# A change to a kernel

A Trainium2 kernel in raw Bass. Each change is traced through the code before it is run; then its result is given, and at the end why.

## The inputs

From the reference program:

~~~python
kernel_name = 'mk_xattn_ffn_d1_seqx_r4_3c2c3c'
~~~

The reference program's inputs, by name, type and shape:

~~~text
x: float32 [16, 256, 256]
ctx_1024: float32 [16, 256, 256]
L0_xattn_ifgate_w: float32 [16, 768]
L0_xattn_ifgate_b: float32 [16]
L0_xattn_outnorm_w: float32 [256]
L0_ffn_w1_w: float32 [1024, 256]
L0_ffn_w1_s: float32 [1024]
L0_ffn_w2_w: float32 [1024, 256]
L0_ffn_w2_s: float32 [1024]
L0_ffn_h1_w: float32 [1024, 1024]
L0_ffn_h1_s: float32 [1024]
L0_ffn_h2_w: float32 [1024, 1024]
L0_ffn_h2_s: float32 [1024]
L0_ffn_w3_w: float32 [256, 1024]
L0_ffn_w3_s: float32 [256]
~~~

## The kernel

This version passes the check below. Parts that the changes do not touch are left out, as marked.

~~~python
from contextlib import ExitStack
import numpy as np
import concourse.bass as bass
from concourse import mybir
ALU = mybir.AluOpType
ACT = mybir.ActivationFunctionType
AX = mybir.AxisListType
F32 = mybir.dt.float32
F32R = mybir.dt.float32r
BF16 = mybir.dt.bfloat16
I32 = mybir.dt.int32
P = 128
BATCH, SEQ, DIM = 16, 256, 256
HEADS, DH = 8, 32
HID = 1024
TILES = SEQ // P
CH = DIM // P
KH = HID // P
ROWGRP = P // DH
DV = DH + 1
CAP = 15.0
SCORE_SCALE = float(1.0 / np.sqrt(DH))
BACKEND_EPS, RMS_EPS, LN_EPS = 5e-05, 1e-06, 1e-05
MASKED = 1e30
RSQRT_SEED = 0x5F3759DF
W = 2
PAIRS = BATCH // W
NT = W * SEQ
Q = W * TILES
BH = W * HEADS
UNIT = 1024
N_W1 = CH * HID // UNIT
UNIT_W1, UNIT_W2 = 0, N_W1
UNIT_H1 = 2 * N_W1
UNIT_H2 = UNIT_H1 + KH
UNIT_W3 = UNIT_H2 + KH
UNITS = UNIT_W3 + KH * DIM // UNIT
COLS = UNITS * UNIT
LOADS = ((0, 2), (0, 2), (1, 2), (1, 2), (1, 1), (1, 3), (2, 4), (2, 4), (3, 2))
LAYERS = 4
GELU = 4
STAGE = 4
RAW = 4
ROW_G, ROW_FLOOR, ROW_CHUNK = 0, 32, 64
ROWS = ROW_CHUNK + BH
GATE_COLS = ROW_FLOOR + BH
ROW_LOW = 64
SPLIT_COLS = ROW_LOW + GATE_COLS
SPLIT_WIDTH = SPLIT_COLS + HEADS
COMPARED_BEFORE_LAST = 6
RSQRT_STEPS = 11
NORM_STEPS = 3 + RSQRT_STEPS
MIX_STEPS = 8 + RSQRT_STEPS + 1
GATE_STEPS = 3
SCAN_STEPS = 6
RESIDUAL_STEPS = 3
MASK_STEPS = W * CH
EXP_STEPS = W * CH
SMAT_STEPS = W * ROWGRP
def build(nc, x, ctx_tok, ctx_t, gate_w, gate_b, outnorm_w, w_cols, scales, w3_s, out):
    with ExitStack() as stack:
        def sb(name, shape, dt=F32):
            return stack.enter_context(nc.sbuf_tensor(name, shape, dt))
        def sem(name):
            return stack.enter_context(nc.semaphore(name))
        x1_kept = nc.dram_tensor("x1_kept", [PAIRS, P, Q, DIM], F32, kind="Internal").ap()
        m_rows = nc.dram_tensor("m_rows", [BH, SEQ], F32, kind="Internal").ap()
        wgt = sb("wgt", [P, COLS], F32R)
        h_hi = [sb(f"h_hi{n}", [P, KH, NT], F32R) for n in range(2)]
        h_lo = [sb(f"h_lo{n}", [P, KH, NT], F32R) for n in range(2)]
        z2_hi, z2_lo = h_hi[1][:, 0:CH], h_lo[1][:, 0:CH]
        keys_hi, keys_lo = h_hi[0][:, 4:4 + CH], h_lo[0][:, 4:4 + CH]
        normed_hi, normed_lo = h_hi[0][:, 6:6 + CH], h_lo[0][:, 6:6 + CH]
        decay = sb("decay", [P, BH * SEQ])
        stage = decay
        h_sq = decay[:, 0:Q * DIM]
        work = sb("work", [P, GELU, NT])
        xs = [sb(f"xs{n}", [P, Q, DIM]) for n in range(2)]
        z = sb("z", [P, Q, DIM])
        zT_buf = sb("zT", [P, CH, NT])
        ctxT_buf = sb("ctxT", [P, CH, NT])
        v_aug = sb("v_aug", [P, Q, HEADS, DV])
        rows = sb("rows", [ROWS, SEQ])
        state = sb("state", [P, W * HEADS * DV])
        num = sb("num", [P, Q * HEADS * DV])
        cols = sb("cols", [P, TILES, ROWS])
        e_cols = sb("e_cols", [P, TILES, 2, BH])
        floor = sb("floor", [P, W, TILES, HEADS])
        k_wt = num[:, 0:W * HEADS * DH].rearrange("p (b h d) -> p b h d", b=W, d=DH)
        heads = num[:].rearrange("p (n e) -> p n e", e=DV)
        gw_in = num[:, 512:512 + 3 * CH * 2 * HEADS].rearrange("p (c g) -> p c g", g=2 * HEADS)
        gw = num[:, 608:608 + 2 * CH * 2 * HEADS].rearrange("p (c g) -> p c g", g=2 * HEADS)
        z2 = num[:, 0:Q * DIM].rearrange("p (q d) -> p q d", q=Q)
        y_tmp = num[:, 0:Q * DIM].rearrange("p (b n) -> p b n", b=W)
        w3s_b = sb("w3s_b", [P, DIM])
        gw_plain = w3s_b[:].rearrange("p (c g) -> p c g", g=2 * ROW_FLOOR)
        gain_b = sb("gain_b", [P, DIM])
        ident = sb("ident", [P, P])
        future = sb("future", [P, P])
        head_mask = sb("head_mask", [P, CH, ROWGRP, DV])
        gw_split = sb("gw_split", [P, 2 * CH, SPLIT_WIDTH], F32R)
        scl = sb("scl", [P, 4, KH])
        gb_in = sb("gb_in", [GATE_COLS, 1])
        gb = sb("gb", [GATE_COLS, 1])
        stats = sb("stats", [P, Q, 6])
        mv = sb("mv", [P, Q, 2])
        nw = sb("nw", [P, 4, Q])
        rms = sb("rms", [P, 4, Q * HEADS])
        den = sb("den", [P, 2, Q * HEADS])
        inexact = sb("inexact", [P, UNITS])
        inexact_sum = sb("inexact_sum", [P, 1])
        general = sb("general", [1, 1], I32)
        ones = sb("ones", [P, 1])
        ps_f = stack.enter_context(nc.psum_tensor("ps_f", [P, 4, NT], F32))
        ps_a = stack.enter_context(nc.psum_tensor("ps_a", [P, 4, NT], F32))
        s_alone = sem("s_alone")
        s_gb0 = sem("s_gb0")
        s_cleared = sem("s_cleared")
        s_const = sem("s_const")
        s_scl = sem("s_scl")
        s_w3s = sem("s_w3s")
        s_gain = sem("s_gain")
        s_gw = sem("s_gw")
        s_gw_plain = sem("s_gw_plain")
        s_spread = sem("s_spread")
        s_gw_clear = sem("s_gw_clear")
        s_gw_whole = sem("s_gw_whole")
        s_gw_split = sem("s_gw_split")
        s_lead = sem("s_lead")
        s_x_first = [sem(f"s_x_first{n}") for n in range(Q)]
        s_var = sem("s_var")
        s_log = sem("s_log")
        s_root = sem("s_root")
        s_z_first = sem("s_z_first")
        s_zT_first = sem("s_zT_first")
        s_zTe_first = sem("s_zTe_first")
        s_near_first = sem("s_near_first")
        s_z2_first = sem("s_z2_first")
        s_z2T_first = sem("s_z2T_first")
        s_z2hi_first = sem("s_z2hi_first")
        s_z2lo_first = sem("s_z2lo_first")
        s_gb = sem("s_gb")
        s_ident = sem("s_ident")
        s_wgt = [sem(f"s_wgt{n}") for n in range(LAYERS)]
        s_raw = [sem(f"s_raw{n}") for n in range(RAW)]
        s_inexact = sem("s_inexact")
        s_inexact_sum = sem("s_inexact_sum")
        s_inexact_all = sem("s_inexact_all")
        s_general = sem("s_general")
        s_unit = [sem(f"s_unit{n}") for n in range(STAGE)]
        s_x1in = sem("s_x1in")
        s_zin = sem("s_zin")
        s_xin = [sem(f"s_xin{n}") for n in range(2)]
        s_ctxT = [sem(f"s_ctxT{n}") for n in range(2)]
        s_v = sem("s_v")
        s_norm1 = sem("s_norm1")
        s_z = sem("s_z")
        s_zT = sem("s_zT")
        s_zTe = sem("s_zTe")
        s_keys_hi = sem("s_keys_hi")
        s_keys_lo = sem("s_keys_lo")
        s_zhi = sem("s_zhi")
        s_zlo = sem("s_zlo")
        s_gate = sem("s_gate")
        s_gate_low = sem("s_gate_low")
        s_gate_sum = sem("s_gate_sum")
        s_gact = sem("s_gact")
        s_scan = sem("s_scan")
        s_mst = sem("s_mst")
        s_mall = [sem(f"s_mall{n}") for n in range(W)]
        s_colT = sem("s_colT")
        s_cols = sem("s_cols")
        s_ecols = sem("s_ecols")
        s_floor = sem("s_floor")
        s_mask = sem("s_mask")
        s_exp = sem("s_exp")
        s_qk = sem("s_qk")
        s_smat = sem("s_smat")
        s_kwt = sem("s_kwt")
        s_st = sem("s_st")
        s_state = sem("s_state")
        s_pv = sem("s_pv")
        s_farmm = sem("s_farmm")
        s_far = sem("s_far")
        s_near = sem("s_near")
        s_num = sem("s_num")
        s_mix = sem("s_mix")
        s_resid = sem("s_resid")
        s_x1kept = sem("s_x1kept")
        s_norm2 = sem("s_norm2")
        s_z2 = sem("s_z2")
        s_z2T = sem("s_z2T")
        s_z2hi = sem("s_z2hi")
        s_z2lo = sem("s_z2lo")
        s_ab = sem("s_ab")
        s_silu = sem("s_silu")
        s_hf = sem("s_hf")
        s_hi1 = sem("s_hi1")
        s_lo1 = sem("s_lo1")
        s_mm = sem("s_mm")
        s_gelu = sem("s_gelu")
        s_hi = sem("s_hi")
        s_lo = sem("s_lo")
        s_ymm = sem("s_ymm")
        s_ysc = sem("s_ysc")
        s_y = sem("s_y")
        s_out = sem("s_out")
        s_tail_scaled = sem("s_tail_scaled")
        s_tail_y = sem("s_tail_y")
        s_tail_out = [sem(f"s_tail_out{n}") for n in range(Q - 1)]
        def first(j):
            return isinstance(j, int) and j == 0
        def zT(j):
            return work[:, 0:CH] if first(j) else zT_buf[:]
        def ctxT(j):
            return work[:, CH:2 * CH] if first(j) else ctxT_buf[:]
        def plain(j):
            return j < W
        gate_low = decay[0:GATE_COLS, Q * DIM:Q * DIM + SEQ]
        gate_sum = decay[0:GATE_COLS, Q * DIM + SEQ:Q * DIM + 2 * SEQ]
        f_row = state[0:BH, 0:SEQ]
        m_row = state[0:BH, SEQ:2 * SEQ]
        gate_out = ps_a[:, 2, 0:SEQ]
        rows_out = ps_a[:, 2, SEQ:SEQ + TILES * ROWS]
        FIRST_WEIGHED = (2, 3, 0, 1)
        LEAD_REDUCED = 10
        def x_landed(j):
            return s_xin[j % 2], 16 * (j // 2 + j % 2)
        def spread_out(h):
            return ps_f[:, h // 2, h % 2 * SEQ:(h % 2 + 1) * SEQ]
        def score_out(j, b, rowgrp):
            return ps_f[:, rowgrp] if first(j) and b else ps_a[:, rowgrp]
        def value_out(j, b, t):
            if first(j):
                return (ps_f if b else ps_a)[:, 2 + t, 0:HEADS * DV]
            return ps_a[:, 2 + b, 0:HEADS * DV]
        def resident(i):
            return xs[i % 2] if isinstance(i, int) else xs[0]
        def turn_of(i):
            return 2 * i % 4 if isinstance(i, int) else 0
        def reuse(eng, semaphore, value):
            if not (isinstance(value, int) and value <= 0):
                eng.wait_ge(semaphore, value)
        def score_tiles(b):
            return decay[:, b * HEADS * SEQ:(b + 1) * HEADS * SEQ].rearrange("p (c r n) -> p c r n", c=CH, r=ROWGRP)
        def decay_of(b, h, t):
            at = ((b * HEADS + h) * TILES + t) * P
            return decay[:, at:at + P]
        ORDER = [u for n in range(N_W1) for u in (UNIT_W1 + n, UNIT_W2 + n)] + list(range(UNIT_H1, UNITS))
        PER_SLOT = [len(range(n, UNITS, STAGE)) for n in range(STAGE)]
        def weights_in(eng, layer):
            eng.wait_ge(s_wgt[layer], 16 * sum(n == layer for n, _ in LOADS))
        def unit_landed(i, u):
            q = ORDER.index(u)
            return s_unit[q % STAGE], 16 * (PER_SLOT[q % STAGE] * i + q // STAGE + 1)
        def if_general(eng, path):
            eng.wait_ge(s_general, 1)
            with eng.If(eng.value_load(general[0:1, 0:1]) != 0):
                with eng.Fori(0, PAIRS) as i:
                    path(i)
        block = stack.enter_context(nc.Block())
        def raw(n):
            return decay[:, n % RAW * UNIT:(n % RAW + 1) * UNIT]
        def marks(n):
            return z[:].rearrange("p q d -> p (q d)")[:, n % 2 * UNIT // 2:(n % 2 + 1) * UNIT // 2].bitcast(BF16)
        @block.sync
        def _(sp):
            def load_z(j):
                sp.wait_ge(s_zT, j)
                sp.dma_start(z[:], x[j]).then_inc(s_zin, 16)
            def load_ctxT(j):
                reuse(sp, s_qk, W * j if j > 1 else 0)
                sp.dma_start(ctxT(j), ctx_t[j]).then_inc(s_ctxT[j % 2], 16)
            def load_v(j):
                reuse(sp, s_pv, Q * j)
                reuse(sp, s_kwt, j)
                sp.dma_start(v_aug[:], ctx_tok[j]).then_inc(s_v, 16)
            def load_x(j):
                reuse(sp, s_out, 16 * (j - 1))
                sp.dma_start(xs[j % 2][:], x[j]).then_inc(s_xin[j % 2], 16)
            def keep_rows(j):
                sp.wait_ge(s_scan, SCAN_STEPS * j + 3)
                for b in range(W):
                    reuse(sp, s_mall[b], 16 * (j - 1))
                sp.dma_start(m_rows, m_row).then_inc(s_mst, 16)
            def spread_max(j):
                sp.wait_ge(s_mst, 16 * j)
                sp.wait_ge(s_pv, Q * j)
                if j == 1:
                    sp.wait_ge(s_lead, LEAD_REDUCED)
                else:
                    sp.wait_ge(s_mix, MIX_STEPS * (j - 2) + 5)
                for b in range(W):
                    part = slice(b * HEADS, (b + 1) * HEADS)
                    sp.dma_start(decay[:, b * HEADS * SEQ:(b + 1) * HEADS * SEQ].rearrange("p (h t) -> p h t", h=HEADS),
                                 m_rows[part].rearrange("(o h) t -> o h t", o=1).to_broadcast([P, HEADS, SEQ]))\
                      .then_inc(s_mall[b], 16)
            def keep_x1(j):
                sp.wait_ge(s_resid, RESIDUAL_STEPS * (j + 1))
                sp.dma_start(x1_kept[j], xs[j % 2][:]).then_inc(s_x1kept, 16)
            def store(i):
                sp.wait_ge(s_y, W * (i + 1))
                sp.dma_start(out[i], xs[i % 2][:]).then_inc(s_out, 16)
            def store_last(i):
                for q in range(Q):
                    b, t = q // TILES, q % TILES
                    if t:
                        sp.wait_ge(s_y, W * i + b + 1)
                    else:
                        sp.wait_ge(s_tail_y, b + 1)
                    sp.dma_start(out[i][:, q], xs[i % 2][:, q]).then_inc(s_out if q == Q - 1 else s_tail_out[q], 16)
            def load_raw(n):
                if n < RAW:
                    sp.wait_ge(s_mix, MIX_STEPS * (PAIRS - 1))
                else:
                    sp.wait_ge(s_inexact, n - RAW + 1)
                sp.dma_start(raw(n), w_cols[:, n * UNIT:(n + 1) * UNIT]).then_inc(s_raw[n % RAW], 16)
# ... lines 318 to 382 left out
            def load_weights(loads):
                for n in loads:
                    layer, units = LOADS[n]
                    start = sum(u for _, u in LOADS[:n]) * UNIT
                    part = slice(start, start + units * UNIT)
                    pool.dma_start(wgt[:, part], w_cols[:, part]).then_inc(s_wgt[layer], 16)
            def place_gate_weights():
                pool.wait_ge(s_gw, 16)
                pool.wait_ge(s_gw_plain, 1)
                dst = gw_plain.rearrange("p c (k e) -> p c k e", k=2)[:, :, :, HEADS:2 * HEADS]
                src = gw_in.rearrange("p c (k g) -> p c k g", k=2)
                pool.tensor_copy(dst[:, 0:CH], src[:, 0:CH]).then_inc(s_gw_plain, 1)
                pool.tensor_tensor(dst[:, CH:2 * CH], src[:, CH:2 * CH], src[:, 2 * CH:3 * CH], ALU.add).then_inc(s_gw_plain, 1)
# ... lines 396 to 410 left out
            def weigh_keys(j):
                pool.wait_ge(s_ecols, j + 1)
                pool.wait_ge(s_v, 16 * j + 16)
                reuse(pool, s_z2T, j)
                for b in range(W):
                    w = e_cols[:, 0, 1, b * HEADS:(b + 1) * HEADS].rearrange("p (h o) -> p h o", o=1).to_broadcast([P, HEADS, DH])
                    last = pool.tensor_tensor(k_wt[:, b], v_aug[:, b * TILES, :, 0:DH], w, ALU.mult)
                last.then_inc(s_kwt, 1)
            def split_keys_low(j):
                pool.wait_ge(s_keys_hi, j - W + 1)
                pool.tensor_tensor(keys_lo, ctxT(j), keys_hi.bitcast(F32), ALU.subtract).then_inc(s_keys_lo, 1)
            def split_normed_low(j):
                pool.wait_ge(s_zhi, j - W + 1)
                pool.tensor_tensor(normed_lo, zT(j), normed_hi.bitcast(F32), ALU.subtract).then_inc(s_zlo, 1)
# ... lines 425 to 453 left out
            def general_path(i):
                pool.sem_inc(s_alone, 1)
# ... lines 456 to 458 left out
            def split_keys(j):
                act.wait_ge(s_ctxT[j % 2], 16 * (j // 2) + 16)
                reuse(act, s_gate, j)
                if j >= 2:
                    act.wait_ge(s_mm, 2 * KH * (j - 2) + KH)
                act.activation(keys_hi, ctxT(j), ACT.Copy).then_inc(s_keys_hi, 1)
# ... lines 465 to 480 left out
            def take_gate_low(j):
                act.wait_ge(s_gate, j + 1)
                act.activation(gate_low, gate_out[ROW_LOW:SPLIT_COLS], ACT.Copy).then_inc(s_gate_low, 1)
            def soft_cap(j):
                if plain(j):
                    act.wait_ge(s_gate, j + 1)
                else:
                    act.wait_ge(s_gate_sum, j - W + 1)
                act.activation(rows[0:GATE_COLS], gate_out[0:GATE_COLS] if plain(j) else gate_sum, ACT.Tanh, bias=gb[:], scale=1.0 / CAP).then_inc(s_gact, 1)
            def softplus(j):
                act.preload_act_table_set("natural_log_exp_and_others")
                act.wait_ge(s_gact, GATE_STEPS * j + 1)
                if j >= 2:
                    act.wait_ge(s_num, j)
                if j == 1:
                    act.wait_ge(s_num, 1)
                act.activation(f_row, rows[ROW_FLOOR:GATE_COLS], ACT.Exp, scale=-CAP).then_inc(s_gact, 1)
                act.wait_ge(s_gact, GATE_STEPS * j + 2)
                act.activation(f_row, f_row, ACT.Ln, bias=1.0).then_inc(s_gact, 1)
            def take_cols(j):
                act.wait_ge(s_colT, j + 1)
                reuse(act, s_mask, MASK_STEPS * j)
                act.activation(cols[:].rearrange("p t r -> p (t r)"), rows_out, ACT.Copy)\
                   .then_inc(s_cols, 1)
            def decay_cols(j):
                act.wait_ge(s_cols, j + 1)
                reuse(act, s_num, j)
                for k, r0 in enumerate((ROW_FLOOR, ROW_CHUNK)):
                    last = act.activation(e_cols[:, :, k, :], cols[:, :, r0:r0 + BH], ACT.Exp)
                last.then_inc(s_ecols, 1)
            def decays(j, b):
                for n in range(CH * b, CH * (b + 1)):
                    act.wait_ge(s_mask, MASK_STEPS * j + n + 1)
                    part = decay[:, n * ROWGRP * SEQ:(n + 1) * ROWGRP * SEQ]
                    act.activation(part, part, ACT.Exp, scale=-1.0).then_inc(s_exp, 1)
            def take_near(j):
                dst = num[:].rearrange("p (b t e) -> p b t e", b=W, t=TILES)[:, :, 0]
                if first(j):
                    act.wait_ge(s_gw_split, 4)
                    act.wait_ge(s_pv, TILES)
                    act.activation(dst[:, 0], value_out(j, 0, 0), ACT.Copy).then_inc(s_near_first, 1)
                    act.wait_ge(s_pv, Q)
                    act.activation(dst[:, 1], value_out(j, 1, 0), ACT.Copy).then_inc(s_near, 1)
                    return
                act.wait_ge(s_pv, Q * j + W)
                act.activation(dst, ps_a[:, 2:4, 0:HEADS * DV], ACT.Copy).then_inc(s_near, 1)
            def root(n, logs, v, y):
                act.wait_ge(s_var, n + 1)
                act.activation(logs, v, ACT.Ln).then_inc(s_log, 1)
                act.wait_ge(s_log, n + 1)
                act.activation(y, logs, ACT.Exp, scale=-0.5).then_inc(s_root, 1)
            def take_z2T(j):
                if first(j):
                    act.wait_ge(s_z2T_first, 1)
                    act.activation(z2_hi[:, 0], ps_a[:, 0], ACT.Copy).then_inc(s_z2hi_first, 1)
                    act.wait_ge(s_z2T, 1)
                    act.activation(z2_hi[:, 1], ps_a[:, 1], ACT.Copy).then_inc(s_z2hi, 1)
                    return
                act.wait_ge(s_z2T, j + 1)
                act.activation(z2_hi, ps_a[:, 0:CH], ACT.Copy).then_inc(s_z2hi, 1)
            def silu(i, m):
                bank = (turn_of(i) + 2 * m) % 4
                act.wait_ge(s_ab, KH * i + m + 1)
                act.activation(work[:, m % 2], ps_f[:, bank], ACT.Silu, scale=scl[:, 0, m:m + 1]).then_inc(s_silu, 1)
            def hi_1(i, m):
                act.wait_ge(s_hf, KH * i + m + 1)
                act.activation(h_hi[0][:, m], work[:, 2 + m % 2], ACT.Copy).then_inc(s_hi1, 1)
# ... lines 548 to 617 left out
            def general_path(i):
                take_z2T(PAIRS + i)
                batch(PAIRS + i, False, False)
            if_general(act, general_path)
        @block.vector
        def _(dve):
            count = {}
            def link(chain, base, ins):
                count[chain] = count.get(chain, 0) + 1
                ins.then_inc(chain, 1)
                dve.wait_ge(chain, base + count[chain])
            def rsqrt(chain, base, tile, n):
                v, half, prod, y = (tile[:, k, 0:n] for k in range(4))
                link(chain, base, dve.tensor_scalar(half.bitcast(I32), v.bitcast(I32), 1, None, ALU.logical_shift_right))
                link(chain, base, dve.tensor_scalar(y.bitcast(I32), half.bitcast(I32), -1.0, float(RSQRT_SEED), ALU.mult, ALU.add))
                for _ in range(3):
                    link(chain, base, dve.tensor_tensor(prod, y, y, ALU.mult))
                    link(chain, base, dve.scalar_tensor_tensor(prod, prod, -0.5, v, ALU.mult, ALU.mult))
                    link(chain, base, dve.scalar_tensor_tensor(y, prod, 1.5, y, ALU.add, ALU.mult))
            def newton(tile, n):
                v, half, prod, y = (tile[:, k, 0:n] for k in range(4))
                link(s_lead, 0, dve.tensor_tensor(prod, y, y, ALU.mult))
                link(s_lead, 0, dve.scalar_tensor_tensor(prod, prod, -0.5, v, ALU.mult, ALU.mult))
                link(s_lead, 0, dve.scalar_tensor_tensor(y, prod, 1.5, y, ALU.add, ALU.mult))
            def first_norm_stats(src, landed):
                for q in range(Q):
                    if landed:
                        dve.wait_ge(s_x_first[q], 16)
                    last = dve.bn_stats(stats[:, q], src[:, q])
                link(s_lead, 0, last)
                for q in range(Q):
                    last = dve.bn_aggr(mv[:, q], stats[:, q])
                link(s_lead, 0, last)
                dve.tensor_scalar(nw[:, 0, 0:Q], mv[:, :, 1], LN_EPS, None, ALU.add).then_inc(s_var, 1)
            def first_norm_apply(root, src, dst, done):
                dve.wait_ge(s_root, root + 1)
                newton(nw, Q)
                for q in range(Q):
                    dve.tensor_scalar(dst[:, q], src[:, q], mv[:, q, 0:1], nw[:, 3, q:q + 1], ALU.subtract, ALU.mult).then_inc(done, 1)
                dve.wait_ge(done, Q)
# ... lines 658 to 669 left out
            def norm_rsqrt(chain, j):
                rsqrt(chain, NORM_STEPS * j - NORM_STEPS, nw, Q)
                assert count[chain] == NORM_STEPS
            def norm_apply(j, src, dst, done):
                for q in range(Q):
                    last = dve.tensor_scalar(dst[:, q], src[:, q], mv[:, q, 0:1], nw[:, 3, q:q + 1], ALU.subtract, ALU.mult)
                last.then_inc(done, 1)
                dve.wait_ge(done, j)
            def norm_1_stats(j):
                if plain(j):
                    dve.wait_ge(*x_landed(j))
                else:
                    dve.wait_ge(s_zin, 16 * (j - W) + 16)
                norm_stats(s_norm1, j, xs[j] if plain(j) else z)
            def norm_1_apply(j):
                if plain(j):
                    dve.wait_ge(s_zT, j)
                norm_apply(j, xs[j] if plain(j) else z, z, s_z)
            def norm_2_stats(j, src):
                norm_stats(s_norm2, j, src)
            def norm_2_apply(j, src):
                norm_apply(j, src, z2, s_z2)
            def add_gate_low(j):
                dve.wait_ge(s_gate_low, j - W + 1)
                dve.tensor_tensor(gate_sum, gate_out[0:GATE_COLS], gate_low, ALU.add).then_inc(s_gate_sum, 1)
            def scan_f(j):
                dve.wait_ge(s_gact, GATE_STEPS * j + GATE_STEPS)
                n = SCAN_STEPS * j
                f = f_row
                dve.tensor_tensor_scan(f, f, f, 0.0, ALU.add, ALU.max).then_inc(s_scan, 1)
            def shift_g(j):
                n = SCAN_STEPS * j
                f = f_row
                dve.wait_ge(s_scan, n + 1)
                g = rows[ROW_G:ROW_G + BH]
                dve.scalar_tensor_tensor(g, g, CAP, f, ALU.mult, ALU.add).then_inc(s_scan, 1)
                dve.wait_ge(s_scan, n + 2)
            def scan_m(j):
                running_max(j)
                offsets(j)
            def running_max(j):
                n = SCAN_STEPS * j
                f, m = f_row, m_row
                g = rows[ROW_G:ROW_G + BH]
                reuse(dve, s_mst, 16 * (j - 1))
                dve.tensor_tensor_scan(m, g, g, -MASKED, ALU.max, ALU.max).then_inc(s_scan, 1)
                dve.wait_ge(s_scan, n + 3)
            def offsets(j):
                f, m = f_row, m_row
                g = rows[ROW_G:ROW_G + BH]
                c = m[:, P - 1:P]
                dve.tensor_tensor(rows[ROW_FLOOR:GATE_COLS], f, m, ALU.subtract).then_inc(s_scan, 1)
                dve.tensor_scalar(rows[ROW_CHUNK:ROWS, 0:P], g[:, 0:P], c, None, ALU.subtract).then_inc(s_scan, 1)
                dve.tensor_scalar(rows[ROW_CHUNK:ROWS, P:SEQ], m[:, P:SEQ], -1.0, c, ALU.mult, ALU.add).then_inc(s_scan, 1)
# ... lines 724 to 739 left out
            def floors(j):
                dve.wait_ge(s_ecols, j + 1)
                e = e_cols[:, :, 0, :].rearrange("p t (b h) -> p b t h", b=W)
                for b in range(W):
                    last = dve.tensor_scalar(floor[:, b], e[:, b], BACKEND_EPS, None, ALU.add)
                last.then_inc(s_floor, 1)
            def weigh_scores(j, b):
                for r in FIRST_WEIGHED if first(j) else range(ROWGRP):
                    dve.wait_ge(s_qk, W * j + b + 1)
                    dve.wait_ge(s_exp, EXP_STEPS * j + CH * (b + 1))
                    s = score_tiles(b)[:, :, r]
                    dve.scalar_tensor_tensor(s, score_out(j, b, r).rearrange("p (c n) -> p c n", c=CH), SCORE_SCALE, s, ALU.mult, ALU.mult)\
                       .then_inc(s_smat, 1)
            def take_state(j):
                dve.wait_ge(s_st, j + 1)
                mask = head_mask[:].rearrange("p c h d -> p (c h d)").rearrange("p (o n) -> p o n", o=1)\
                    .to_broadcast([P, W, HEADS * DV])
                dve.tensor_tensor(state[:].rearrange("p (b n) -> p b n", b=W), ps_a[:, 0:W, 0:HEADS * DV], mask, ALU.mult)\
                   .then_inc(s_state, 1)
            def take_far(j):
                dve.wait_ge(s_farmm, j + 1)
                far = state[:].rearrange("p (b h d) -> p b h d", b=W, d=DV)
                u = e_cols[:, 1, 1, :].rearrange("p (b h o) -> p b h o", b=W, o=1).to_broadcast([P, W, HEADS, DV])
                dve.tensor_tensor(far, ps_a[:, 0:W, 0:HEADS * DV].rearrange("p b (h d) -> p b h d", d=DV), u, ALU.mult)\
                   .then_inc(s_far, 1)
            def take_num(j):
                dve.wait_ge(s_far, j + 1)
                dve.wait_ge(s_pv, Q * j + Q)
                dst = num[:].rearrange("p (b t e) -> p b t e", b=W, t=TILES)[:, :, 1]
                dve.tensor_tensor(dst, ps_a[:, 2:4, 0:HEADS * DV], state[:].rearrange("p (b n) -> p b n", b=W), ALU.add)\
                   .then_inc(s_num, 1)
# ... lines 771 to 775 left out
                dst = num[:].rearrange("p (b t e) -> p b t e", b=W, t=TILES)[:, b, 1]
                far = state[:].rearrange("p (b n) -> p b n", b=W)[:, b]
                added = dve.tensor_tensor(dst, value_out(0, b, 1), far, ALU.add)
                if b:
                    added.then_inc(s_num, 1)
                    dve.wait_ge(s_num, 1)
                else:
                    link(s_lead, 0, added)
            def first_square(b):
                n = TILES * HEADS
                at = slice(b * n, (b + 1) * n)
                sq = h_sq.rearrange("p (n d) -> p n d", d=DH)[:, at]
                if b:
                    dve.wait_ge(s_near, 1)
                else:
                    dve.wait_ge(s_near_first, 1)
                link(s_lead, 0, dve.tensor_tensor(sq, heads[:, at, 0:DH], heads[:, at, 0:DH], ALU.mult))
                link(s_lead, 0, dve.tensor_reduce(rms[:, 2, at], sq, AX.X, ALU.add))
            def first_mix():
                total = heads[:, :, DH]
                dve.wait_ge(s_floor, 1)
                link(s_lead, 0, dve.scalar_tensor_tensor(den[:, 0], total, -1.0, total, ALU.mult, ALU.max))
                link(s_lead, 0, dve.scalar_tensor_tensor(den[:, 0], den[:, 0], BACKEND_EPS,
                                                         floor[:].rearrange("p b t h -> p (b t h)"), ALU.add, ALU.max))
                link(s_lead, 0, dve.reciprocal(den[:, 1], den[:, 0]))
                link(s_lead, 0, dve.tensor_tensor(rms[:, 2], rms[:, 2], den[:, 1], ALU.mult))
                link(s_lead, 0, dve.scalar_tensor_tensor(rms[:, 2], rms[:, 2], 1.0 / DH, den[:, 1], ALU.mult, ALU.mult))
                dve.tensor_scalar(rms[:, 0], rms[:, 2], RMS_EPS, None, ALU.add).then_inc(s_var, 1)
                dve.wait_ge(s_root, 2)
                newton(rms, Q * HEADS)
                link(s_lead, 0, dve.tensor_tensor(den[:, 0], rms[:, 3], den[:, 1], ALU.mult))
            def mix_divide(j):
                count[s_mix] = 0
                base = MIX_STEPS * (j - 1)
                total = heads[:, :, DH]
                dve.wait_ge(s_near, j + 1)
                dve.wait_ge(s_num, j + 1)
                dve.wait_ge(s_floor, j + 1)
                link(s_mix, base, dve.scalar_tensor_tensor(den[:, 0], total, -1.0, total, ALU.mult, ALU.max))
                link(s_mix, base, dve.scalar_tensor_tensor(den[:, 0], den[:, 0], BACKEND_EPS,
                                                           floor[:].rearrange("p b t h -> p (b t h)"), ALU.add, ALU.max))
                link(s_mix, base, dve.reciprocal(den[:, 1], den[:, 0]))
            def mix_square(j):
                base = MIX_STEPS * (j - 1)
                sq = h_sq.rearrange("p (n d) -> p n d", d=DH)
                link(s_mix, base, dve.tensor_tensor(sq, heads[:, :, 0:DH], heads[:, :, 0:DH], ALU.mult))
                link(s_mix, base, dve.tensor_reduce(rms[:, 2], sq, AX.X, ALU.add))
                link(s_mix, base, dve.tensor_tensor(rms[:, 2], rms[:, 2], den[:, 1], ALU.mult))
                link(s_mix, base, dve.scalar_tensor_tensor(rms[:, 2], rms[:, 2], 1.0 / DH, den[:, 1], ALU.mult, ALU.mult))
                link(s_mix, base, dve.tensor_scalar(rms[:, 0], rms[:, 2], RMS_EPS, None, ALU.add))
            def mix_rsqrt(j):
                base = MIX_STEPS * (j - 1)
                rsqrt(s_mix, base, rms, Q * HEADS)
                link(s_mix, base, dve.tensor_tensor(den[:, 0], rms[:, 3], den[:, 1], ALU.mult))
                assert count[s_mix] == MIX_STEPS
            def residual(j):
                n = RESIDUAL_STEPS * j
                h = heads[:, :, 0:DH]
                per_head = den[:, 0].rearrange("p (h o) -> p h o", o=1).to_broadcast([P, Q * HEADS, DH])
                dve.tensor_tensor(h, h, per_head, ALU.mult).then_inc(s_resid, 1)
                dve.wait_ge(s_resid, n + 1)
                if j == 0:
                    dve.wait_ge(s_gain, 17)
                split = h.rearrange("p (q h) d -> p q h d", q=Q)
                gain = gain_b[:].rearrange("p (o h d) -> p o h d", o=1, d=DH).to_broadcast([P, Q, HEADS, DH])
                dve.tensor_tensor(split, split, gain, ALU.mult).then_inc(s_resid, 1)
                dve.wait_ge(s_resid, n + 2)
                if j:
                    dve.wait_ge(*x_landed(j))
                kept = xs[j % 2][:].rearrange("p q (h d) -> p (q h) d", d=DH)
                dve.tensor_tensor(kept, h, kept, ALU.add).then_inc(s_resid, 1)
                dve.wait_ge(s_resid, n + 3)
            def take_z2T(j):
                if first(j):
                    dve.wait_ge(s_z2hi_first, 1)
                    dve.tensor_tensor(z2_lo[:, 0], ps_a[:, 0], z2_hi[:, 0].bitcast(F32), ALU.subtract).then_inc(s_z2lo_first, 1)
                    dve.wait_ge(s_z2hi, 1)
                    dve.tensor_tensor(z2_lo[:, 1], ps_a[:, 1], z2_hi[:, 1].bitcast(F32), ALU.subtract).then_inc(s_z2lo, 1)
                    return
                dve.wait_ge(s_z2hi, j + 1)
                dve.tensor_tensor(z2_lo, ps_a[:, 0:CH], z2_hi.bitcast(F32), ALU.subtract).then_inc(s_z2lo, 1)
            def swiglu(i, m):
                n = KH * i + m
                bank = (turn_of(i) + 2 * m + 1) % 4
                dve.wait_ge(s_silu, n + 1)
                if m >= 2:
                    dve.wait_ge(s_lo1, n - 1)
                dve.scalar_tensor_tensor(work[:, 2 + m % 2], ps_f[:, bank], scl[:, 1, m:m + 1], work[:, m % 2],
                                         ALU.mult, ALU.mult).then_inc(s_hf, 1)
            def lo_1(i, m):
                dve.wait_ge(s_hi1, KH * i + m + 1)
                dve.tensor_tensor(h_lo[0][:, m], work[:, 2 + m % 2], h_hi[0][:, m].bitcast(F32), ALU.subtract).then_inc(s_lo1, 1)
            def lo(i, layer, m):
                dve.wait_ge(s_hi, 2 * KH * i + KH * layer + m + 1)
                dve.tensor_tensor(h_lo[1 - layer][:, m], work[:, m % GELU], h_hi[1 - layer][:, m].bitcast(F32),
                                  ALU.subtract).then_inc(s_lo, 1)
            def finish(i):
                kept = resident(i)[:].rearrange("p (b t) d -> p b (t d)", b=W)
                scale = w3s_b[:].rearrange("p (o d) -> p o d", o=1).to_broadcast([P, TILES, DIM])
                if first(i):
                    dve.wait_ge(s_w3s, 16)
                for b in range(W):
                    dve.wait_ge(s_ymm, Q * i + W * TILES - W + b + 1)
                    bank = (turn_of(i) + b) % 4
                    dve.tensor_tensor(y_tmp[:, b].rearrange("p (t d) -> p t d", t=TILES),
                                      ps_f[:, bank].rearrange("p (t d) -> p t d", t=TILES), scale, ALU.mult).then_inc(s_ysc, 1)
                if isinstance(i, int):
                    dve.wait_ge(s_x1kept, 16 * i + 16)
                for b in range(W):
                    dve.wait_ge(s_ysc, W * i + b + 1)
                    dve.tensor_tensor(kept[:, b], y_tmp[:, b], kept[:, b], ALU.add).then_inc(s_y, 1)
            def finish_last(i):
                for q in range(Q):
                    b, t = q // TILES, q % TILES
                    at, bank = slice(t * DIM, (t + 1) * DIM), (turn_of(i) + q) % 4
                    dve.wait_ge(s_ymm, Q * i + q + 1)
                    scaled = dve.tensor_tensor(y_tmp[:, b, at], ps_f[:, bank, 0:DIM], w3s_b[:], ALU.mult)
                    if t:
                        scaled.then_inc(s_ysc, 1)
                        dve.wait_ge(s_ysc, W * i + b + 1)
                    else:
                        scaled.then_inc(s_tail_scaled, 1)
                        dve.wait_ge(s_tail_scaled, b + 1)
                        dve.wait_ge(s_x1kept, 16 * i + 16)
                    kept = resident(i)[:, q]
                    dve.tensor_tensor(kept, y_tmp[:, b, at], kept, ALU.add).then_inc(s_y if t else s_tail_y, 1)
            def compare(n):
                if n == 0:
                    for layer in range(LAYERS):
                        weights_in(dve, layer)
                dve.wait_ge(s_raw[n % RAW], 16 * (n // RAW) + 16)
                if n >= 2:
                    dve.wait_ge(s_inexact, n - 1)
                dve.scalar_tensor_tensor(marks(n), raw(n), 1.0, wgt[:, n * UNIT:(n + 1) * UNIT].bitcast(F32),
                                         ALU.mult, ALU.not_equal, accum_out=inexact[:, n:n + 1]).then_inc(s_inexact, 1)
            def sum_inexact():
                dve.wait_ge(s_inexact, UNITS)
                dve.tensor_reduce(inexact_sum[:], inexact[:], AX.X, ALU.add).then_inc(s_inexact_sum, 1)
            def decide():
                dve.wait_ge(s_inexact_all, 1)
                dve.tensor_scalar(general[:], ps_a[0:1, 0, 0:1], 0.0, None, ALU.is_gt).then_inc(s_general, 1)
            def batch(i, a_stage, g_stage, last=False):
                j, g = i + 1, i + 2
                for m in range(KH):
                    swiglu(i, m)
                    if m >= 1:
                        lo_1(i, m - 1)
                lo_1(i, KH - 1)
                if a_stage:
                    masks(j)
                    floors(j)
                    weigh_scores(j, 0)
                for m in range(KH):
                    lo(i, 0, m)
                    if a_stage and m == 1:
                        weigh_scores(j, 1)
                    if g_stage and m == 3:
                        norm_1_stats(g)
                    if g_stage and m == 4:
                        norm_rsqrt(s_norm1, g)
                        norm_1_apply(g)
                    if a_stage and m == 5:
                        take_state(j)
                    if a_stage and m == 6:
                        take_far(j)
                    if a_stage and m == 7:
                        take_num(j)
                        mix_divide(j)
                    if last:
                        compare(COMPARED_BEFORE_LAST + m)
                if a_stage:
                    mix_square(j)
                    mix_rsqrt(j)
                    residual(j)
                    norm_2_stats(j, xs[j % 2])
                for m in range(KH):
                    lo(i, 1, m)
                    if a_stage and m == 1:
                        norm_rsqrt(s_norm2, j)
                        norm_2_apply(j, xs[j % 2])
                    if g_stage and m == 2:
                        add_gate_low(g)
                    if g_stage and m == 3:
                        scan_f(g)
                        shift_g(g)
                    if g_stage and m == 4:
                        scan_m(g)
                    if last:
                        compare(COMPARED_BEFORE_LAST + KH + m)
                    elif a_stage and not g_stage and m >= KH - COMPARED_BEFORE_LAST:
                        compare(m - KH + COMPARED_BEFORE_LAST)
                if last:
                    sum_inexact()
                if a_stage:
                    take_z2T(j)
                if last:
                    finish_last(i)
                    decide()
                else:
                    finish(i)
            dve.memset(rows[:], 0.0).then_inc(s_cleared, 1)
            dve.memset(state[:, 0:2 * SEQ], 0.0).then_inc(s_cleared, 1)
            first_norm_stats(xs[0], True)
            first_norm_apply(0, xs[0], z, s_z_first)
            dve.wait_ge(s_const, 16)
            dve.tensor_scalar(gb[:], gb_in[:], 1.0 / CAP, None, ALU.mult).then_inc(s_gb, 1)
            norm_1_stats(1)
            norm_rsqrt(s_norm1, 1)
            scan_f(0)
            shift_g(0)
            scan_m(0)
            norm_1_apply(1)
            dve.wait_ge(s_ident, 8)
            masks(0, (0,))
            masks(0, (1,), (0,))
            weigh_scores(0, 0)
            masks(0, (1,), (1,))
            floors(0)
            take_state(0)
            weigh_scores(0, 1)
            take_far(0)
            first_num(0)
            first_square(0)
            first_num(1)
            first_square(1)
            assert count[s_lead] == LEAD_REDUCED, count[s_lead]
            first_mix()
            residual(0)
            first_norm_stats(xs[0], False)
            scan_f(1)
            first_norm_apply(2, xs[0], z2, s_z2_first)
            shift_g(1)
            running_max(1)
            take_z2T(0)
            offsets(1)
            dve.wait_ge(s_scl, 16)
            for i in range(PAIRS):
                batch(i, i + 1 < PAIRS, i + 2 < PAIRS, last=i == PAIRS - 1)
            def general_path(i):
                g = PAIRS + i
                dve.wait_ge(s_x1in, 16 * i + 16)
                norm_2_stats(g, xs[0])
                norm_rsqrt(s_norm2, g)
                norm_2_apply(g, xs[0])
                take_z2T(g)
                batch(g, False, False)
            if_general(dve, general_path)
        @block.tensor
        def _(pe):
            def turn(src, to, done):
                for c in range(CH):
                    for q in range(Q):
                        last = pe.transpose(to[:, c, q * P:(q + 1) * P], src[:, q, c * P:(c + 1) * P], ident[:])
                last.then_inc(done, 1)
            def turn_z(j):
                pe.wait_ge(s_z, j)
                if j >= 2:
                    pe.wait_ge(s_num, j)
                else:
                    pe.wait_ge(s_far, j)
                turn(z, ps_a[:, 0:CH], s_zT)
            def turn_first(src, ready, half_done, done):
                for q in range(Q):
                    pe.wait_ge(ready, q + 1)
                    for c in range(CH):
                        last = pe.transpose(ps_a[:, c, q * P:(q + 1) * P], src[:, q, c * P:(c + 1) * P], ident[:])
                        if q == Q - 1:
                            last.then_inc(done if c else half_done, 1)
            def turn_z2(j):
                pe.wait_ge(s_z2, j)
                if isinstance(j, int) and 0 < j < PAIRS - 1:
                    pe.wait_ge(s_zhi, j)
                turn(z2, ps_a[:, 0:CH], s_z2T)
            def plain_gates(j, source, base):
                to = gate_out[0:GATE_COLS]
                for c in range(CH):
                    if first(j) and base == 0:
                        pe.wait_ge(s_zTe if c else s_zTe_first, 1)
                    for b in range(W):
                        at = slice(HEADS * (1 - b), HEADS * (1 - b) + GATE_COLS)
                        last = pe.matmul(to, gw_plain[:, base + c, at], source[:, c, b * SEQ:(b + 1) * SEQ],
                                         start=(base == CH and b == 0 and c == 0), stop=(base == 0 and b == W - 1 and c == CH - 1))
                return last
            def plain_gates_keys(j):
                pe.wait_ge(s_gw_plain, 3)
                pe.wait_ge(s_ctxT[j], 16)
                if j:
                    pe.wait_ge(s_near, 1)
                plain_gates(j, ctxT(j), CH)
            def plain_gates_normed(j):
                if not first(j):
                    pe.wait_ge(s_zTe, j + 1)
                plain_gates(j, zT(j), 0).then_inc(s_gate, 1)
            def spread_maxima(b, h0):
                for h in (h0, h0 + 1):
                    row = b * HEADS + h
                    last = pe.matmul(spread_out(h), ident[:, row:row + 1].to_broadcast([P, P]), state[:, SEQ:2 * SEQ],
                                     start=True, stop=True)
                last.then_inc(s_spread, 1)
            def gates(j):
                pe.wait_ge(s_gw_split, 4)
                pe.wait_ge(s_keys_lo, j - W + 1)
                pe.wait_ge(s_zTe, j + 1)
                pe.wait_ge(s_num, j)
                to = gate_out[0:SPLIT_COLS]
                for b in range(W):
                    at = slice(HEADS * (1 - b), HEADS * (1 - b) + SPLIT_COLS)
                    for c in range(CH):
                        for part in (keys_hi, keys_lo):
                            pe.matmul(to, gw_split[:, CH + c, at], part[:, c, b * SEQ:(b + 1) * SEQ],
                                      start=(b == 0 and c == 0 and part is keys_hi), stop=False)
                pe.wait_ge(s_zlo, j - W + 1)
                for b in range(W):
                    at = slice(HEADS * (1 - b), HEADS * (1 - b) + SPLIT_COLS)
                    for c in range(CH):
                        for part in (normed_hi, normed_lo):
                            last = pe.matmul(to, gw_split[:, c, at], part[:, c, b * SEQ:(b + 1) * SEQ], start=False,
                                             stop=(b == W - 1 and c == CH - 1 and part is normed_lo))
                last.then_inc(s_gate, 1)
            def turn_rows(j):
                pe.wait_ge(s_scan, SCAN_STEPS * j + SCAN_STEPS)
                for t in range(TILES):
                    last = pe.transpose(rows_out[:, t * ROWS:(t + 1) * ROWS], rows[:, t * P:(t + 1) * P], ident[0:ROWS, 0:ROWS])
                last.then_inc(s_colT, 1)
            def scores(j, b):
                if b == 0:
                    pe.wait_ge(s_zTe, j + 1)
                    pe.wait_ge(s_cols, j + 1)
                    reuse(pe, s_z2lo, j)
                    reuse(pe, s_num, j)
                elif first(j):
                    pe.wait_ge(s_mask, MASK_STEPS)
                else:
                    pe.wait_ge(s_smat, SMAT_STEPS * j + ROWGRP)
                for t in range(TILES):
                    for c in range(CH):
                        for r in range(ROWGRP):
                            d = slice(r * DH, (r + 1) * DH)
                            col = (c * TILES + t) * P
                            at = slice((b * TILES + t) * P, (b * TILES + t + 1) * P)
                            last = pe.matmul(score_out(j, b, r)[:, col:col + P], ctxT(j)[d, c, at], zT(j)[d, c, at], start=True, stop=True)
                last.then_inc(s_qk, 1)
            def make_state(j):
                pe.wait_ge(s_kwt, j + 1)
                pe.wait_ge(s_smat, SMAT_STEPS * j + (ROWGRP if first(j) else SMAT_STEPS))
                for b in range(W):
                    for c in range(CH):
                        h = slice(c * ROWGRP, (c + 1) * ROWGRP)
                        last = pe.matmul(ps_a[:, b, c * ROWGRP * DV:(c + 1) * ROWGRP * DV], k_wt[:, b, h, :],
                                         v_aug[:, b * TILES, h, :], start=True, stop=True)
                last.then_inc(s_st, 1)
            def first_values(b, part):
                pe.wait_ge(s_smat, ROWGRP * b + 2 * part + 2)
                for r in FIRST_WEIGHED[2 * part:2 * part + 2]:
                    for h in (r, r + ROWGRP):
                        for t in range(TILES):
                            last = pe.matmul(value_out(0, b, t)[:, h * DV:(h + 1) * DV], decay_of(b, h, t), v_aug[:, b * TILES + t, h, :],
                                             start=True, stop=True)
                last.then_inc(s_pv, 1)
            def values(j, t, b):
                if t == 1:
                    pe.wait_ge(s_near, j + 1)
                for h in range(HEADS):
                    last = pe.matmul(value_out(j, b, t)[:, h * DV:(h + 1) * DV], decay_of(b, h, t), v_aug[:, b * TILES + t, h, :],
                                     start=True, stop=True)
                last.then_inc(s_pv, 1)
            def read_state(j):
                pe.wait_ge(s_state, j + 1)
                for b in range(W):
                    at = slice((b * TILES + 1) * P, (b * TILES + 2) * P)
                    for c in range(CH):
                        n = ROWGRP * DV
                        last = pe.matmul(ps_a[:, b, c * n:(c + 1) * n], zT(j)[:, c, at],
                                         state[:, (b * CH + c) * n:(b * CH + c + 1) * n], start=True, stop=True)
                last.then_inc(s_farmm, 1)
            def columns(u, col, width, as_is):
                if as_is:
                    slot = ORDER.index(u) % STAGE
                    return stage[:, slot * UNIT + col:slot * UNIT + col + width]
                return wgt[:, u * UNIT + col:u * UNIT + col + width]
            def moving(a, as_is):
                return a.bitcast(F32) if as_is else a
            def swiglu(i, m, as_is):
                bank = (turn_of(i) + 2 * m) % 4
                if m == 1:
                    reuse(pe, s_ysc, W * i)
                if m >= 2:
                    pe.wait_ge(s_hf, KH * i + m - 1)
                per = KH // N_W1
                for half, base in enumerate((UNIT_W1, UNIT_W2)):
                    if as_is and m % per == 0:
                        pe.wait_ge(*unit_landed(i - PAIRS, base + m // per))
                    for c in range(CH):
                        w = columns(base + m // per, (m % per * CH + c) * P, P, as_is)
                        if first(i) and m == 0:
                            pe.wait_ge(s_z2hi if c else s_z2hi_first, 1)
                        pe.matmul(ps_f[:, bank + half], w, moving(z2_hi[:, c], as_is), start=(c == 0), stop=False)
                        if first(i) and m == 0:
                            pe.wait_ge(s_z2lo if c else s_z2lo_first, 1)
                        last = pe.matmul(ps_f[:, bank + half], w, moving(z2_lo[:, c], as_is), start=False, stop=(c == CH - 1))
                last.then_inc(s_ab, 1)
# ... lines 1177 to 1240 left out
            def count_inexact():
                pe.wait_ge(s_inexact_sum, 1)
                pe.matmul(ps_a[0:1, 0, 0:1], inexact_sum[:], ones[:], start=True, stop=True).then_inc(s_inexact_all, 1)
# ... lines 1244 to 1256 left out
                def after_2(m):
                    if a_stage and m == 3:
                        scores(j, 1)
                    if a_stage and m == 5:
                        make_state(j)
                        values(j, 0, 0)
                    if a_stage and m == 6:
                        read_state(j)
                def after_3(m):
                    if g_stage and m == 2:
                        gates(g)
                    if a_stage and m == 6:
                        turn_z2(j)
                    if g_stage and m == 7:
                        turn_rows(g)
                def within_2(m):
                    if a_stage and m == 6:
                        values(j, 0, 1)
                    if a_stage and m == 7:
                        values(j, 1, 0)
                def between_2(k):
                    pass
                def between_3(k):
                    if a_stage and k == 0:
                        values(j, 1, 1)
                    if g_stage and k == 3:
                        turn_z(g)
                def within_3(m):
                    pass
# ... lines 1286 to 1293 left out
            def keep_clock(products, bank=3):
                for _ in range(products):
                    pe.matmul(ps_f[:, bank, 0:P], ident[:], ident[:], start=True, stop=True)
# ... lines 1297 to 1333 left out
            def general_path(i):
                turn_z2(PAIRS + i)
                batch(PAIRS + i, False, False, as_is=True)
            if_general(pe, general_path)
def kernel(x, ctx_1024, L0_xattn_ifgate_w, L0_xattn_ifgate_b, L0_xattn_outnorm_w, L0_ffn_w1_w, L0_ffn_w1_s, L0_ffn_w2_w,
# ... lines 1339 to 1341 left out
    def tok(a):
        return np.ascontiguousarray(np.asarray(a).reshape(PAIRS, Q, P, DIM).transpose(0, 2, 1, 3))
# ... lines 1344 to 1347 left out
    def up(w):
        return np.asarray(w).reshape(N_W1, KH // N_W1, P, CH, P).transpose(0, 4, 1, 3, 2).reshape(N_W1, P, UNIT)
    def square(w):
        return np.asarray(w).reshape(KH, P, KH, P).transpose(0, 3, 2, 1).reshape(KH, P, UNIT)
    def down(w):
        n = KH * DIM // UNIT
        return np.asarray(w).reshape(DIM, n, KH // n, P).transpose(1, 3, 2, 0).reshape(n, P, UNIT)
# ... lines 1355 to 1370 left out
    args = {n: nc.dram_tensor(n, a.shape, F32, kind="ExternalInput").ap() for n, a in arrays.items()}
    out = nc.dram_tensor("out", (PAIRS, P, Q, DIM), F32, kind="ExternalOutput").ap()
# ... lines 1373 to 1376 left out
~~~

## The check

Each version is built for the chip and then run in the instruction-level simulator with its race detector on. The run must end, and the outputs must be finite and agree with the reference within bounds. A version can fail by a data race, a semaphore race, a deadlock, NaN or inf, wrong values, a read of memory that it has not written, or a refusal by the build. The simulator fills memory that was never written with NaN and refuses most reads of bytes that still belong to an earlier tile. The race detector takes semaphore waits and drains, with what follows from them, as order. Queue order serves between TensorE's matmuls and transposes, except in the row-tile case below; on another engine it does not order a compute instruction's write after an earlier compute instruction's read, whatever the distance. It also counts as data races, when nothing orders them, two engines on one PSUM bank and 32-partition quadrant, reads included; two matmuls from different row tiles of one tiling mode into one bank and quadrant; and two Pool instructions in which different Q7 cores both read or both write the same 16 partitions, the cores being counted from each operand's start partition. A wait on an engine's compute instruction covers its earlier compute instructions. Most reads of SBUF or PSUM bytes last written under another tensor's name are refused, padding included.

## Change 1, to the kernel above

~~~diff
--- before.py
+++ after.py
@@ -111,6 +111,7 @@
         inexact_sum = sb("inexact_sum", [P, 1])
         general = sb("general", [1, 1], I32)
         ones = sb("ones", [P, 1])
+        s_wb = sem("s_wb")
         ps_f = stack.enter_context(nc.psum_tensor("ps_f", [P, 4, NT], F32))
         ps_a = stack.enter_context(nc.psum_tensor("ps_a", [P, 4, NT], F32))
         s_alone = sem("s_alone")
@@ -973,6 +974,10 @@
                     decide()
                 else:
                     finish(i)
+            dve.memset(zT_buf[:], 0.0).then_inc(s_wb, 1)
+            dve.wait_ge(s_wb, 1)
+            dve.transpose(ctxT_buf[32:64, 0, 0:256], zT_buf[0:32, 0, 0:256]).then_inc(s_wb, 1)
+            dve.wait_ge(s_wb, 2)
             dve.memset(rows[:], 0.0).then_inc(s_cleared, 1)
             dve.memset(state[:, 0:2 * SEQ], 0.0).then_inc(s_cleared, 1)
             first_norm_stats(xs[0], True)
~~~

### Trace

1. Hunk by hunk.
   - Hunk 1 adds one semaphore, `s_wb`, and no memory.
   - Hunk 2 adds four VectorE lines at the head of the vector program, after the function definitions and before `dve.memset(rows[:], 0.0)`. They are a memset of all of `zT_buf` ([128, 2, 512] F32), a wait for 1, a transpose from `zT_buf[0:32, 0, 0:256]` into `ctxT_buf[32:64, 0, 0:256]`, and a wait for 2.

2. `s_wb` counts. The memset increments to 1 and `wait_ge(s_wb, 1)` is met by that alone. The transpose increments to 2 and `wait_ge(s_wb, 2)` is met by that alone. Nothing printed uses `s_wb` elsewhere, and both increments and waits sit on VectorE in sequence, so there is no second way to meet either wait and no cycle. The declared semaphores come to somewhat over a hundred, below the 256 that the Trainium skill gives per NeuronCore, of which some are reserved.

3. Are the operands legal? Both are SBUF, F32, 32 partitions by 256 columns, which is eight 32x32 blocks. The Trainium skill states that VectorE transposes in 32x32 blocks and lands in SBUF. The input starts at partition 0 and the output at partition 32, both quadrant boundaries. There is one tensor input, so the hang with two inputs in different quadrants cannot arise. The extents stay inside `[P, CH, NT]`.

4. Is the source written before it is read? `memset(zT_buf[:])` covers all 128 partitions and 1024 columns under that same name, and the wait for 1 stands before the transpose. The read returns zeros, with neither NaN nor a foreign name.

5. Who else touches `zT_buf`? `zT(j)` returns `work[:, 0:CH]` for j = 0 and `zT_buf` from j = 1. The fill for j = 1 is in the omitted `take_zT`, which follows the PE turn of z. `turn_z(j)` waits `s_z` at j, incremented by `norm_1_apply(1)` on VectorE well after `wait_ge(s_wb, 2)`. If the copy waits for that turn, it follows the memset, and the zeros are replaced. `take_zT` itself is left out, but the data it copies cannot exist earlier.

6. Who else touches `ctxT_buf`? `ctxT(j)` gives `work[:, CH:2*CH]` for j = 0, so batch 0 does not use it. For j = 1 the writer is `load_ctxT(1)` on the sync queue: `sp.dma_start(ctxT(j), ctx_t[j]).then_inc(s_ctxT[j % 2], 16)`. It covers all 128 partitions and both chunks, hence partitions 32 to 63 of chunk 0, columns 0 to 255, exactly where the transpose writes.

7. What orders the DMA of step 6 after the transpose? Its only guard is `reuse(sp, s_qk, W * j if j > 1 else 0)`. With j = 1 the value is 0, and `reuse` emits no wait for a value of 0 or less. So the load carries no dependence on VectorE. It was written for a buffer with no earlier user. From j = 2 the value is 4 or more, and those loads are ordered.

8. Could an earlier wait on the sync queue supply the order? The startup order of sync calls is in the omitted lines. The printed helpers narrow it.
   - `load_x(1)` has `reuse(sp, s_out, 0)`: no wait.
   - `load_v(0)` has values 0 and 0: no wait.
   - `spread_max(1)` waits `s_mst` for 16, so one `keep_rows` precedes it. That is `keep_rows(1)`, since batch 0 uses the PE path `spread_maxima`; its wait is `s_scan` for 9.
   - `load_v(1)` waits `s_pv` for 4, and `load_z(j)` waits `s_zT`.
   
   Only if one of these waiting calls stands before `load_ctxT(1)` would the queue give the order. The helper's zero guard suggests an early prefetch, and `plain_gates_keys(1)` consumes the keys soon after `s_near` reaches 1.

9. Does a consumer order the two? `plain_gates_keys(1)` waits `s_ctxT[1]` for 16, which orders it after the DMA. Its `s_near` wait places it after VectorE work too, but that orders the reader and leaves the two writers unordered. VectorE waits on no `s_ctxT` before its transpose.

10. Effects on neighbours. The following memsets of `rows` and `state` touch other bytes. `first_norm_stats` waits for each `s_x_first[q]` as before. Starting VectorE later moves no semaphore count.

11. Weighing. The new semaphore, the operands, the source initialisation and `zT_buf` close. What remains is two writes to `ctxT_buf[32:64, 0, 0:256]`: VectorE's transpose and the DMA of `load_ctxT(1)`, whose own guard is empty. No printed line orders them, so the race detector should report a write-write race. Wrong values would need the zeros to land last, and VectorE writes them at its very start. The unseen startup order on sync is the one thing that could save it. The forecast is a data race.

Verdict before the run: it fails with a data race (chance of passing: 13 in 100).

### Result

The version failed with a data race.

~~~text
RaceCondition: Single-core race (core 0)
WRITE(ctxT) without proper synchronization with prior op WRITE(ctxT) which is DVE instruction #2, but this WRITE is only synchronized with DVE instructions through #0. The current op is SDMA packets on HWDGE queue of SP (qSPDynamicHW) engines 0,1,2,3,4,5,6,7,8,9,10,11,12,13,14,15 (#6 on engine 0).
Prior Instruction I-1929 : DVE StreamTranspose wait:S[s_wb]>=1 out=[dt.float32@ctxT_set+32768:[[1024, 32], [1, 256]]] in=[dt.float32@zT_set:[[1024, 32], [1, 256]]]  update:S[s_wb]++1
Current Instruction I-59 :  SP DMACopy out=[dt.float32@ctxT_set:[[1024, 128], [1, 1024]]] in=[dt.float32@ctx_t_set+131072:[[1024, 128], [1, 1024]]] queue=qSPDynamicHW mode=Copy oob_is_err=True cce_op=AluOpType.bypass single_packet=False ant_dge_precooked=True  update:S[s_ctxT1]+=16
~~~

## Trying a fix

Step 7 found it: the DMA `I-59` of `load_ctxT(1)` rewrites what the transpose `I-1929`, DVE instruction #2, wrote, while its queue is synchronized only through DVE #0. The load needs a wait for `s_wb` at 2; the empty `reuse` guard is the place.

~~~diff
--- before.py
+++ after.py
@@ -272,4 +272,6 @@
             def load_ctxT(j):
                 reuse(sp, s_qk, W * j if j > 1 else 0)
+                if j == 1:
+                    sp.wait_ge(s_wb, 2)
                 sp.dma_start(ctxT(j), ctx_t[j]).then_inc(s_ctxT[j % 2], 16)
             def load_v(j):
~~~

The transpose raises `s_wb` to 2, so the load follows both new VectorE writes, and later loads on the sync queue inherit that order. VectorE reaches 2 without waiting on any other engine, so no deadlock can arise. The remaining risk is the left-out writer of `zT_buf`, which likely follows `s_z` and so the memset. A pass is very likely. Chance of passing: 95 in 100.

The patched version passed the check.

The run confirms that a wait for `s_wb` at 2 ahead of `load_ctxT(1)` orders both writes; the patched version was not run on a chip. This cures the fault and keeps every line of the change. It gives up the freedom of that load, and of later sync calls behind it, to start while VectorE runs the new memset and transpose. What the forecast says of the writer of `zT_buf` was a guess at left-out lines.

## Why change 1 failed

The rule comes from the check: two writes to the same bytes by VectorE and a DMA need an order by semaphore. In the passing kernel no printed line writes `ctxT_buf` before this load, since batch 0 uses `work`, so an empty guard sufficed.

A chip is exposed too: the Trainium skill calls unsynchronised concurrent access a real hazard. Zeros landing last would corrupt the keys of pair 1.

The trace in hindsight. Step 7 decided it and holds: the load for j = 1 has no wait of its own. Step 6 named the exact bytes.

Step 8 rested on left-out lines, the startup order of the sync calls. The message settles that doubt: whatever stood before the load gave no order after the transpose, so none of the waiting calls supplied it. The word "only" in step 8 was too narrow: `keep_x1(0)`, had it stood ahead of the load, would have given the order too, by its wait for `s_resid` at 3. Step 5 rested on the omitted `take_zT`. The patched version keeps the memset of `zT_buf`, and the check found nothing there.

To carry over. When a startup write is added to a buffer that a DMA later fills, evaluate that DMA's guard at its first trip, and the waits ahead of it on its queue: a `reuse` whose value is 0 gives no order, and a wait on the writing engine itself does not hold the DMA's queue when another engine issues the DMA.
